# A change to a kernel

A Trainium2 kernel in raw Bass. Each change is traced through the code before it is run; then its result is given, and at the end why.

## The inputs

From the reference program:

~~~python
kernel_name = 'mk_macaron_d1_jaxref_r8_591c04'
~~~

The reference program's inputs, by name, type and shape:

~~~text
L0_attn_x: float32 [4, 512, 128]
L0_attn_Wa: float32 [128, 16]
L0_attn_ba: float32 [16]
L0_attn_We: float32 [128, 16]
L0_attn_be: float32 [16]
L0_attn_Wi: float32 [128, 128]
L0_attn_Wo: float32 [128, 128]
L0_attn_Wv: float32 [128, 128]
L0_attn_Wout: float32 [128, 128]
L0_attn_chi: float32 [16]
L0_attn_beta_p: float32 [16]
L0_attn_iv_p: float32 [16]
L0_attn_ov_p: float32 [16]
L0_ffn_gate_w: float32 [128, 8]
L0_ffn_Wg: float32 [8, 128, 256]
L0_ffn_Wu: float32 [8, 128, 256]
L0_ffn_Wd: float32 [8, 256, 128]
~~~

## The kernel

This version passes the check below. Parts that the changes do not touch are left out, as marked.

~~~python
import math
from contextlib import ExitStack
import concourse.bass as bass
from concourse import mybir
P = 128
F32 = mybir.dt.float32
F32R = mybir.dt.float32r
F16 = mybir.dt.float16
BF16 = mybir.dt.bfloat16
U32 = mybir.dt.uint32
I32 = mybir.dt.int32
ALU = mybir.AluOpType
ACT = mybir.ActivationFunctionType
AX = mybir.AxisListType
# ... lines 15 to 17 left out
class Steps:
    def __init__(self, eng, sem, turn=0, per=0):
        self.eng, self.sem, self.before, self.n, self.per = eng, sem, turn * per, 0, per
    def did(self, ins):
        self.n += 1
        ins.then_inc(self.sem, 1)
    def settle(self):
        self.eng.wait_ge(self.sem, self.before + self.n)
    def end_turn(self):
        assert self.n == self.per, (self.n, self.per)
def macaron_block(nc, x_in, Wa, ba, We, be, Wi, Wo, Wv, Wout, chi, beta_p, iv_p, ov_p, gate_w, Wg, Wu, Wd, out):
    B, S, D = x_in.shape
    H = Wa.shape[1]
    DH = D // H
    E, _, I = Wg.shape
    K = max(1, int(S / E * 2))
    C = S // P
    CL = C // 2
    T = B * C
    BE = B * E
    MI = I // P
    G = 4
    HG = H // G
    PARTS = 4
    ROWS = PARTS * DH
    TILE = P // 2
    MAX_ROW = TILE - 1
# ... lines 45 to 48 left out
    with ExitStack() as ctx:
        def sb(name, shape, dt=F32):
            return ctx.enter_context(nc.sbuf_tensor(name, shape, dt))
        def sem(name):
            return ctx.enter_context(nc.semaphore(name))
        ident = sb("ident", [P, P])
# ... lines 55 to 98 left out
        slot = sb("slot", [P, C, BE], F16)
# ... lines 100 to 105 left out
        part_hi = sb("part_hi", [P, 2, 2, S], F32R)
        part_lo = sb("part_lo", [P, 2, 2, S], F32R)
        v_end, g_end = T * (D + 2 * H), T * (D + 4 * H)
        vae_and_gates = sb("vae_and_gates", [P, g_end + T * 2 * H])
        vae = vae_and_gates[:, 0:v_end].rearrange("p (t f) -> p t f", t=T)
        gate_exp = vae_and_gates[:, v_end:g_end].rearrange("p (t f) -> p t f", t=T)
        gate_one = vae_and_gates[:, g_end:g_end + T * 2 * H].rearrange("p (t f) -> p t f", t=T)
        expression = sb("expression", [P, T, H])
        z_weight = sb("z_weight", [P, T, H])
        stacks = sb("stacks", [P, 2, G, PAIRS, S], F32R)
        q_stack, k_stack = stacks[:, 0], stacks[:, 1]
# ... lines 117 to 124 stand in the diff
        work = heads_out[0:2 * BE, :, 0:S // 2]
# ... lines 126 to 131 stand in the diff
        hidden = vae_and_gates[:, 0:2 * MI * B * K].rearrange("p (u m s) -> p u m s", u=2, m=MI)
        silu = heads_out
        wy_hi = part_hi[:].rearrange("p u q (b d) -> p u (q b) d", d=D)[:, :, 0:B]
        wy_lo = part_hi[:].rearrange("p u q (b d) -> p u (q b) d", d=D)[:, :, B:2 * B]
        moeT = combined[:].rearrange("p (b c) d -> p b (c d)", b=B)
# ... lines 137 to 139 left out
        parts_dram = nc.dram_tensor("parts_dram", [2, B, H, DH, PARTS, S], F32, kind="Internal").ap()
        k_rows_dram = nc.dram_tensor("k_rows_dram", [TILE - ROWS, G * PAIRS * S], F32, kind="Internal").ap()
        ps = ctx.enter_context(nc.psum_tensor("ps", [P, 8, 512], F32))
        consts_made = sem("consts_made")
        pool_consts = sem("pool_consts")
        ident_made = sem("ident_made")
        eps_made = sem("eps_made")
        attention_consts = sem("attention_consts")
        ones_row_made, k_rows_stored, k_rows_filled = sem("ones_row_made"), sem("k_rows_stored"), sem("k_rows_filled")
        x_loaded = [sem(f"x_loaded{b}") for b in range(B)]
        gate_loaded = sem("gate_loaded")
        attn_weights_loaded = sem("attn_weights_loaded")
        out_stored = sem("out_stored")
        def by(n, name):
            return [sem(f"{name}{i}") for i in range(n)]
        dve_norm, var_ready, std_ready = by(3, "dve_norm"), by(3, "var_ready"), by(3, "std_ready")
        xn_ready, xn_turned, xnT_ready = by(3, "xn_ready"), by(3, "xn_turned"), by(3, "xnT_ready")
        pool_halves, halves_ready = by(2, "pool_halves"), by(2, "halves_ready")
        logits_ready, dve_route, shifted_ready = by(2, "logits_ready"), by(2, "dve_route"), by(2, "shifted_ready")
        exp_ready, affinity_ready, affinity_turned = by(2, "exp_ready"), by(2, "affinity_ready"), by(2, "affinity_turned")
        threshold_ready, threshold_turned = by(2, "threshold_ready"), by(2, "threshold_turned")
        marks_ready, marks_counted, pool_facts, facts_ready = (
            by(2, "marks_ready"), by(2, "marks_counted"), by(2, "pool_facts"), by(2, "facts_ready"))
        slot_ready = by(2, "slot_ready")
        pick_ready, gathered, picked_ready = by(2, "pick_ready"), by(2, "gathered"), by(2, "picked_ready")
        facts_gathered, slot_facts_ready = by(2, "facts_gathered"), by(2, "slot_facts_ready")
        expert_loaded = [by(2, f"expert_loaded{l}_") for l in range(2)]
        w_hi_ready, w_lo_ready = by(2, "w_hi_ready"), by(2, "w_lo_ready")
        gate_up_done, silu_ready = by(2, "gate_up_done"), by(2, "silu_ready")
        hidden_ready = by(2, "hidden_ready")
        down_done = by(2, "down_done")
        down_copied, down_turned = by(2, "down_copied"), by(2, "down_turned")
        weighted_ready = by(2, "weighted_ready")
        place_ready = by(2, "place_ready")
        scatter_ready = by(2, "scatter_ready")
        scatter_done = by(2, "scatter_done")
# ... lines 176 to 182 stand in the diff
            sem("swap_ready"), sem("wout_swapped"), sem("dve_rot"), sem("act_rot"), sem("rot_ready"))
        stacks_loaded, max_rows_loaded = by(G, "stacks_loaded"), by(G, "max_rows_loaded")
        max_scores_ready = sem("max_scores_ready")
        max_taken = sem("max_taken")
        max_turned, max_rows_ready = sem("max_turned"), sem("max_rows_ready")
        scores_ready = sem("scores_ready")
        probs_ready = sem("probs_ready")
        probs_used = sem("probs_used")
# ... lines 191 to 217 stand in the diff
            return 2 + 2 * (n % 3)
        block = ctx.enter_context(nc.Block())
        @block.sync
        def _(sp):
            for b in range(B):
                sp.dma_start(x[:, b * C:(b + 1) * C, :], x_in[b].rearrange("(c p) d -> p c d", p=P)).then_inc(x_loaded[b], 16)
            sp.dma_start(gate_sb[:], gate_w).then_inc(gate_loaded, 16)
            def load_expert(l, e, u):
                sp.dma_start(w_gu[:, u:u + 1, 0, :], Wg.rearrange("e d i -> d e i")[:, bass.ds(e, 1), :]).then_inc(expert_loaded[l][u], 16)
                sp.dma_start(w_gu[:, u:u + 1, 1, :], Wu.rearrange("e d i -> d e i")[:, bass.ds(e, 1), :]).then_inc(expert_loaded[l][u], 16)
                sp.dma_start(wd_sb[:, u:u + 1], Wd.rearrange("e (m p) d -> p e m d", p=P)[:, bass.ds(e, 1)]).then_inc(expert_loaded[l][u], 16)
            load_expert(0, 0, 0)
            load_expert(0, 1, 1)
            for dst, src in ((wi_sb[:], Wi), (wo_sb[:], Wo), (wvae_sb[:, 0:D], Wv), (wvae_sb[:, D:D + H], Wa),
                             (wvae_sb[:, D + H:], We), (wout_sb[:], Wout),
                             (bias_row[:, D:D + H], ba.rearrange("(a h) -> a h", a=1).broadcast_to([P, H])),
                             (bias_row[:, D + H:], be.rearrange("(a h) -> a h", a=1).broadcast_to([P, H]))):
                sp.dma_start(dst, src).then_inc(attn_weights_loaded, 16)
            for n, param in enumerate((beta_p, iv_p, ov_p, chi)):
                each_row = param.rearrange("(h r a) -> h r a", r=1, a=1).broadcast_to([H, DH, 1])
                sp.dma_start(head_params[:, n:n + 1], each_row).then_inc(attn_weights_loaded, 16)
            sp.wait_ge(consts_made, 7)
            quarter_rows = k_rows_dram.rearrange("r (q n t) -> (r q) n t", q=4, t=S // 2)
            sp.dma_start(quarter_rows, zeros[:].bitcast(F32).unsqueeze(1).broadcast_to([P, 4, S // 2])).then_inc(k_rows_stored, 16)
            sp.wait_ge(k_rows_stored, 16)
            sp.wait_ge(ones_row_made, 1)
            sp.dma_start(k_rows_dram[TILE - ROWS - 1:TILE - ROWS].rearrange("r (a t) -> r a t", t=64),
                         ones_row[:].unsqueeze(1).broadcast_to([1, G * PAIRS * S // 64, 64])).then_inc(k_rows_stored, 16)
            def load_experts(l):
                with sp.Fori(1, E // 2) as i:
                    for u in range(2):
                        sp.wait_ge(down_done[l], 2 * i + (u - 1))
# ... lines 250 to 262 stand in the diff
                    for jj in range(2):
                        sp.dma_start(stack[TILE * jj:TILE * jj + ROWS, g].bitcast(F32),
                                     rows[g, jj, bass.ds(b, 1)].squeeze(0)).then_inc(stacks_loaded[g], 16)
# ... lines 266 to 273 stand in the diff
                sp.dma_start(k_stack[TILE * jj + ROWS:TILE * jj + TILE].bitcast(F32).rearrange("r g pp t -> r (g pp t)"),
# ... lines 275 to 282 stand in the diff
                load_stacks(0, g)
            load_max_rows(0, 0)
            store_parts(2)
            store_parts(3)
# ... lines 287 to 294 stand in the diff
                    sp.wait_ge(scores_ready, n * EXP_UNITS + 1)
                    load_stacks(b + 1, (step + 3) % G)
                    load_max_rows(n + 1, (step + 1) % G)
            for step in range(1, G - 1):
                load_max_rows((B - 1) * G + step + 1, step + 1)
            sp.wait_ge(down_done[0], E)
# ... lines 301 to 303 left out
            for b in range(B):
                sp.wait_ge(x_added[1], b + 1)
                sp.dma_start(out[b].rearrange("(c p) d -> p c d", p=P), x[:, b * C:(b + 1) * C, :]).then_inc(out_stored, 16)
            sp.wait_ge(out_stored, 16 * B)
        @block.gpsimd
        def _(pool):
# ... lines 310 to 312 left out
            nc.gpsimd.memset(ident[:], 0.0).then_inc(pool_consts, 1)
# ... lines 314 to 331 left out
            def attention_constants():
                nc.gpsimd.memset(bias_row[:, 0:D], 0.0).then_inc(pool_consts, 1)
                nc.gpsimd.memset(v_ext[:], 0.0).then_inc(pool_consts, 1)
                pool.wait_ge(pool_consts, 4)
                nc.gpsimd.memset(v_ext[:, :, :, :, DH + 1:DH + 2], 1.0).then_inc(attention_consts, 1)
# ... lines 337 to 343 left out
            def affinity_parts(l):
                parts = facts[:].rearrange("p (h cl) b e w -> p cl h (b e) w", cl=CL)
# ... lines 346 to 350 left out
                for n in range(3):
                    for cl in range(CL):
                        last = nc.gpsimd.tensor_copy(parts[:, cl, :, :, 2 + n], sources[n][:, cl])
                        last.then_inc(pool_facts[l] if n < 2 else facts_ready[l], 1)
                    if n < 2:
                        done += CL
                        pool.wait_ge(pool_facts[l], done)
                        for cl in range(CL):
                            nc.gpsimd.tensor_tensor(rest[:, n, cl], sources[n][:, cl], parts[:, cl, :, :, 2 + n], ALU.subtract).then_inc(pool_facts[l], 1)
                        done += CL
                        pool.wait_ge(pool_facts[l], done)
            def split_weights(l):
# ... lines 363 to 369 left out
                with pool.Fori(0, E // 2 - 1) as i:
                    for o in (2, 3):
                        split(i, o)
            halves(0)
            affinity_parts(0)
            split_weights(0)
# ... lines 376 to 393 stand in the diff
        @block.scalar
        def _(act):
            def root(n, b):
                t = slice(b * C, (b + 1) * C)
                act.wait_ge(var_ready[n], C * (b + 1))
                nc.scalar.activation(std[:, t], mean_var[:, t, 1], ACT.Sqrt, bias=norm_eps[:]).then_inc(std_ready[n], 1)
            def copy_xnT(n, b):
                act.wait_ge(xn_turned[n], b + 1)
                nc.scalar.copy(xnT[:, b, :], ps[:, b, :]).then_inc(xnT_ready[n], 1)
# ... lines 403 to 408 left out
            def round_weights(l, i, o):
# ... lines 410 to 413 left out
                nc.scalar.copy(w_hi[:, u].rearrange("p k i -> p (k i)"), w_gu[:, u].rearrange("p k i -> p (k i)")).then_inc(w_hi_ready[l], 1)
            def route(l):
# ... lines 416 to 421 left out
                for n in range(2 * B):
                    b, first = n // 2, 4 * (n % 2)
# ... lines 424 to 427 left out
            def experts(l):
# ... lines 429 to 433 left out
                def copy_down(i, o):
                    act.wait_ge(down_done[l], after(i, o, 1, 1))
                    nc.scalar.copy(down_out[:], ps[:, 6, :]).then_inc(down_copied[l], 1)
                silus(0, 0)
                with act.Fori(0, E // 2 - 1) as i:
# ... lines 439 to 453 left out
                copy_xnT(0, b)
            route(0)
            experts(0)
            def copy_qk_hi(b):
# ... lines 458 to 468 stand in the diff
            copy_qk_hi(0)
            root(1, 2)
            copy_xnT(1, 1)
            copy_xnT(1, 2)
# ... lines 473 to 477 left out
            copy_max_rows(0, 0)
            act.wait_ge(vae_ready, T // 2)
            nc.scalar.activation(gate_exp, vae[:, :, D:], ACT.Exp, scale=-1.0).then_inc(gate_exp_ready, 1)
            def copy_heads(n, slot):
# ... lines 482 to 497 stand in the diff
            with act.Fori(0, B - 1) as b:
                for step in range(1, G + 1):
                    attend(b, step, True, True)
            for step in range(1, G):
                attend(B - 1, step, True, step < G - 1)
# ... lines 503 to 513 left out
        def _(dve):
# ... lines 515 to 521 left out
            def norm_apply(n, b, steps):
# ... lines 523 to 526 left out
                for t in range(b * C, (b + 1) * C):
                    nc.vector.tensor_scalar(xn[:, t, :], x[:, t, :], mean_var[:, t, 0:1], rstd[:, t:t + 1],
                                            ALU.subtract, ALU.mult).then_inc(xn_ready[n], 1)
            def rotation_angles(steps):
# ... lines 531 to 548 left out
                nc.vector.tensor_scalar(hp[:, 9:10], hp[:, 7:8], math.pi / 2, None, ALU.add).then_inc(rot_ready, 1)
            def rotation_rows(steps):
# ... lines 551 to 562 left out
                nc.vector.scalar_tensor_tensor(out=w_rot[:], in0=ps[:, 7, 0:D], scalar=hp[:, 14:15], in1=w_rot[:],
                                               op0=ALU.mult, op1=ALU.add).then_inc(rot_ready, 1)
            def route(l):
                steps = Steps(dve, dve_route[l])
                logits = ps[:, 4, 0:T * E].rearrange("p (t e) -> p t e", e=E)
                sh, ex, af = (a[:].rearrange("p cl h b e -> p (cl h b) e") for a in (shifted, expo, affinity))
# ... lines 569 to 571 left out
                nc.vector.tensor_tensor(sh, logits, top[:].unsqueeze(2).broadcast_to([P, T, E]), ALU.subtract).then_inc(shifted_ready[l], 1)
# ... lines 573 to 577 left out
                nc.vector.tensor_tensor(af, ex, rtotal[:].unsqueeze(2).broadcast_to([P, T, E]), ALU.mult).then_inc(affinity_ready[l], 1)
# ... lines 579 to 597 left out
                nc.vector.tensor_copy(threshold_row[:], threshold[:].broadcast_to([BE, P])).then_inc(threshold_ready[l], 1)
# ... lines 599 to 602 left out
                for kind, op in enumerate((ALU.is_gt, ALU.is_equal)):
                    for h in range(2):
                        nc.vector.tensor_tensor(marks[:, kind, CL * h:CL * h + CL], aff[:, :, h],
                                                ps[:, 6, 0:BE].unsqueeze(1).broadcast_to([P, CL, BE]), op).then_inc(marks_ready[l], 1)
# ... lines 607 to 619 left out
                nc.vector.scalar_tensor_tensor(out=slot[:], in0=slot_before[:], scalar=1.0, in1=taken[:],
                                               op0=ALU.add, op1=ALU.mult).then_inc(slot_ready[l], 1)
# ... lines 622 to 629 left out
                nc.vector.tensor_reduce(indexT[:].rearrange("p b e -> p (b e)"), facts_by_slot[:, :, 0:2], AX.X, ALU.add).then_inc(slot_facts_ready[l], 1)
                nc.vector.tensor_reduce(gateT[:].rearrange("p b e -> p (b e)"), facts_by_slot[:, :, 2:5], AX.X, ALU.add).then_inc(slot_facts_ready[l], 1)
            def experts(l):
# ... lines 633 to 638 left out
                def gate_times_up(i, o):
                    u = o % 2
                    for m in range(MI):
                        dve.wait_ge(silu_ready[l], after(i, o, MI, m + 1))
                        dve.wait_ge(gate_up_done[l], after(i, o, 2 * MI, 2 * m + 2))
                        nc.vector.tensor_tensor(hidden[:, u, m, :], silu[:, m, :], ps[:, 5 - m, :], ALU.mult).then_inc(hidden_ready[l], 1)
                def weigh(i, o, before=True):
# ... lines 646 to 649 left out
                    nc.vector.tensor_tensor(weighted[:], ps[:, 7, :].rearrange("p (b d) -> p b d", b=B),
                                            gateT[:, :, bass.ds(2 * i + o, 1)].broadcast_to([P, B, D]), ALU.mult).then_inc(weighted_ready[l], 1)
# ... lines 652 to 662 left out
                with dve.Fori(0, E // 2 - 1) as i:
# ... lines 664 to 668 left out
            def add_moe(l, b):
                dve.wait_ge(moe_turned[l], b + 1)
                xs = x[:, b * C:(b + 1) * C, :].rearrange("p c d -> p (c d)")
                nc.vector.tensor_tensor(xs, xs, ps[:, 4 + b, :], ALU.add).then_inc(x_added[l], 1)
            def take_max(n, step, u):
                g = step % G
# ... lines 675 to 681 stand in the diff
            steps = Steps(dve, dve_norm[0])
            for b in range(B):
                dve.wait_ge(x_loaded[b], 16)
                norm_stats(0, b, steps)
                if b > 0:
                    norm_apply(0, b - 1, steps)
            norm_apply(0, B - 1, steps)
            route(0)
            experts(0)
            def split_qk_lo(b):
# ... lines 692 to 698 stand in the diff
                for w in range(2):
                    n = 2 * b + w
                    dve.wait_ge(vae_projected, n + 1)
                    nc.vector.tensor_tensor(vae[:, 2 * n:2 * n + 2, :], ps[:, 6 + w, 0:2 * (D + 2 * H)].rearrange("p (t f) -> p t f", t=2),
                                            bias_row[:].unsqueeze(1).broadcast_to([P, 2, D + 2 * H]), ALU.add).then_inc(vae_ready, 1)
            steps = Steps(dve, dve_norm[1])
# ... lines 705 to 720 left out
            take_maxima(0, range(MAX_UNITS))
            split_qk_lo(3)
            take_maxima(1, range(MAX_UNITS // 2))
            add_bias(3)
            take_maxima(1, range(MAX_UNITS // 2, MAX_UNITS))
            dve.wait_ge(gate_exp_ready, 1)
            nc.vector.tensor_scalar(gate_one, gate_exp, 1.0, None, ALU.add).then_inc(gate_one_ready, 1)
            dve.wait_ge(gate_one_ready, 1)
# ... lines 729 to 769 stand in the diff
            def add_attention(b):
                dve.wait_ge(attention_out, b + 1)
                xs = x[:, b * C:(b + 1) * C, :].rearrange("p c d -> p (c d)")
# ... lines 773 to 790 stand in the diff
            add_attention(3)
            norm_apply(2, 2, norm_steps)
            norm_apply(2, 3, norm_steps)
            route(1)
# ... lines 795 to 798 left out
        def _(pe):
            def chunk(c):
                return slice(c * P, (c + 1) * P)
            def turn_xn(n, b):
                for c in range(C):
                    pe.wait_ge(xn_ready[n], C * b + c + 1)
                    last = nc.tensor.transpose(ps[:, b, chunk(c)], xn[:, C * b + c, :], ident[:])
                last.then_inc(xn_turned[n], 1)
            def logits(l, b):
                pe.wait_ge(xnT_ready[2 * l], b + 1)
                for c in range(C):
                    col = ((c % CL * 2 + c // CL) * B + b) * E
                    last = nc.tensor.matmul(ps[:, 4, col:col + E], xnT[:, b, chunk(c)], gate_sb[:], start=True, stop=True)
                last.then_inc(logits_ready[l], 1)
            def route(l):
                pe.wait_ge(affinity_ready[l], 1)
                for cl in range(CL):
                    last = nc.tensor.transpose(ps[0:2 * BE, 5, chunk(cl)], affinity[:, cl].rearrange("p h b e -> p (h b e)"), ident[:])
                last.then_inc(affinity_turned[l], 1)
# ... lines 818 to 822 left out
                nc.tensor.transpose(ps[:, 6, 0:BE], threshold_row[:], ident[0:BE, 0:BE]).then_inc(threshold_turned[l], 1)
# ... lines 824 to 829 left out
                for lag in range(2, C + 1):
                    last = nc.tensor.matmul(before[:, :, lag:C + 1], ones[:], marks[:, :, 0:C + 1 - lag], start=False, stop=lag == C, skip_group_check=True)
                last.then_inc(marks_counted[l], 1)
                if l == 0:
                    pe.wait_ge(rot_ready, 2)
                for b in range(B):
# ... lines 836 to 838 left out
                    for hf in range(2):
# ... lines 840 to 842 left out
                        for c in range(C):
                            pe.wait_ge(pick_ready[l], C * b + c + 1)
                            for k, half in enumerate((xn_hi, xn_lo)):
                                last = nc.tensor.matmul(ps[:, pick_bank(n) + k, :], half[:, C * b + c, :], pick[:, b, c, 4 * hf:4 * hf + 4, :],
                                                        start=(c == 0), stop=(c == C - 1))
                        last.then_inc(gathered[l], 1)
                    for e in range(E):
                        col = 5 * (b * E + e)
                        for c in range(C):
                            last = nc.tensor.matmul(ps[:, 1, col:col + 5], pick[:, b, c, e, :], facts[:, c, b, e, :], start=(c == 0), stop=(c == C - 1))
                last.then_inc(facts_gathered[l], 1)
            def experts(l):
# ... lines 855 to 871 left out
                def down(i, o):
                    u = o % 2
                    pe.wait_ge(hidden_ready[l], after(i, o, MI, 2 * MI))
                    for m in range(MI):
                        last = nc.tensor.matmul(ps[:, 6, :], wd_sb[:, u, m, :], hidden[:, u, m, :], start=(m == 0), stop=(m == MI - 1))
                    last.then_inc(down_done[l], 1)
                def turn_down(i, o):
                    pe.wait_ge(down_copied[l], after(i, o, 1, 1))
                    pe.wait_ge(weighted_ready[l], after(i, o, 1, 1))
                    for b in range(B):
                        last = nc.tensor.transpose(ps[:, 7, chunk(b)], down_out[:, chunk(b)], ident[:])
                    last.then_inc(down_turned[l], 1)
                def scatter(i, o, final):
# ... lines 885 to 887 left out
                    for b in range(B):
                        nc.tensor.matmul(ps[:, b, :], wy_hi[:, u, b, :], place[:, u, b, :], start=False, stop=False, skip_group_check=True)
                        last = nc.tensor.matmul(ps[:, b, :], wy_lo[:, u, b, :], place[:, u, b, :], start=False, stop=final, skip_group_check=True)
                        if final:
                            last.then_inc(scattered[l], 1)
                    if not final:
                        last.then_inc(scatter_done[l], 1)
# ... lines 895 to 912 left out
                for b in range(B):
                    pe.wait_ge(moeT_ready[l], b + 1)
                    for c in range(C):
                        last = nc.tensor.transpose(ps[:, 4 + b, chunk(c)], moeT[:, b, chunk(c)], ident[:])
                    last.then_inc(moe_turned[l], 1)
# ... lines 918 to 926 left out
            def project_qk(b):
# ... lines 928 to 930 left out
                for qk, w in enumerate((wi_sb, wo_sb)):
                    if b > 0:
                        pe.wait_ge(qk_lo_ready, 2 * (b - 1) + qk + 1)
                    nc.tensor.matmul(ps[:, 4 + qk, :], w[:], xnT[:, b, :], start=True, stop=True).then_inc(qk_projected, 1)
            def project_vae(b):
# ... lines 936 to 938 left out
                for w in range(2):
                    if b > 0:
                        pe.wait_ge(vae_ready, 2 * (b - 1) + w + 1)
                    if b == 3 and w == 1:
                        pe.wait_ge(max_rows_ready, 1)
                    for c in range(2):
                        f = slice(c * (D + 2 * H), (c + 1) * (D + 2 * H))
                        last = nc.tensor.matmul(ps[:, 6 + w, f], xnT[:, b, chunk(2 * w + c)], wvae_sb[:], start=True, stop=True)
                    last.then_inc(vae_projected, 1)
# ... lines 948 to 954 left out
            turn_xn(1, 3)
            project_qk(2)
            project_vae(2)
            def max_scores(n, step, u):
# ... lines 959 to 979 stand in the diff
                if c == 0:
                    pe.wait_ge(values_ready, 2 * n + 2)
                    pe.wait_ge(heads_copied, n + 1)
                for j in range(HG):
# ... lines 984 to 995 stand in the diff
                pe.wait_ge(max_rows_loaded[g], (b + step // G) * 32 + 32)
                has_max = not last_batch or step < 2
                if has_max:
# ... lines 999 to 1010 stand in the diff
                            turn_combined(done)
                        if k % 4 == 2 and done < B - 1:
                            project_out(done)
                    if k == 1 and not first:
                        products(n - 1, (g - 1) % G, C - 1)
# ... lines 1016 to 1035 stand in the diff
            pe.wait_ge(vae_ready, 2 * B)
            pe.wait_ge(qk_lo_ready, 2 * B)
            attend(0, 0, first=True)
            with pe.Fori(0, B - 1) as b:
                for step in range(1, G + 1):
                    attend(b, step)
            def turn_combined(b):
                pe.wait_ge(heads_normed, G * (b + 1) + 1)
                if 0 < b < B - 1:
                    pe.wait_ge(combinedT_ready, b)
                for c in range(C):
                    last = nc.tensor.transpose(ps[:, TURN_BANK[b], chunk(c)], combined[:, C * b + c, :], ident[:])
                last.then_inc(combined_turned, 1)
            def project_out(b):
                pe.wait_ge(combinedT_ready, b + 1)
                if 0 < b < B - 1:
                    pe.wait_ge(x_attended, b)
                for c in range(C):
                    last = nc.tensor.matmul(ps[:, OUT_BANK[b], chunk(c)], combinedT[:, b, chunk(c)], w_rot[:], start=True, stop=True)
                last.then_inc(attention_out, 1)
# ... lines 1056 to 1062 stand in the diff
            turn_xn(2, 1)
            pe.wait_ge(x_attended, B)
            logits(1, 0)
            turn_xn(2, 2)
            logits(1, 1)
# ... lines 1068 to 1094 left out
~~~

## The check

Each version is built for the chip and then run in the instruction-level simulator with its race detector on. The run must end, and the outputs must be finite and agree with the reference within bounds. A version can fail by a data race, a semaphore race, a deadlock, NaN or inf, wrong values, a read of memory that it has not written, or a refusal by the build. The simulator fills memory that was never written with NaN and refuses most reads of bytes that still belong to an earlier tile.

## Change 1, to the kernel above

~~~diff
--- before.py
+++ after.py
@@ -117,8 +117,8 @@
         picked = stacks[:].rearrange("p n g q s -> p n (g q s)").rearrange("p n (e b s) -> p n e b s", e=E, b=B)
         place = sb("place", [P, 2, B, S], F32R)
         v_ext = sb("v_ext", [P, G, C, HG, VW])
-        neg_max = sb("neg_max", [P, G, C, HG])
-        max_rows = sb("max_rows", [HG, 2, S], F32R)
+        neg_max = sb("neg_max", [P, G, HG, C])
+        max_rows = sb("max_rows", [HG * C, 2, P], F32R)
         probs = sb("probs", [P, C, HG, S])
         pick = probs[:].rearrange("p k c s -> p (k c s)").bitcast(F16).rearrange("p (b c e s) -> p b c e s", b=B, c=C, e=E)
         heads_out = sb("heads_out", [P, 2, S])
@@ -126,6 +126,8 @@
         den_a = sb("den_a", [P, C, HG])
         den_b = sb("den_b", [P, C, HG])
         den_r = sb("den_r", [P, C, HG])
+        HEAD_COLS = DH + 2
+        turned = sb("turned", [P, C, HG, HEAD_COLS])
         combined = sb("combined", [P, T, D])
         combinedT = xnT
         picked_hi, picked_lo = picked[:, 0], picked[:, 1]
@@ -176,7 +178,7 @@
         scattered, moeT_ready = by(2, "scattered"), by(2, "moeT_ready")
         moe_turned, x_added = by(2, "moe_turned"), by(2, "x_added")
         qk_projected, qk_hi_ready, qk_lo_ready = sem("qk_projected"), sem("qk_hi_ready"), sem("qk_lo_ready")
-        hi_stored, lo_stored = ([by(2, f"{name}_stored{u}_") for u in range(2)] for name in ("hi", "lo"))
+        parts_stored = [by(2, f"parts_stored{u}_") for u in range(2)]
         vae_projected, vae_ready = sem("vae_projected"), sem("vae_ready")
         gate_exp_ready, gate_one_ready, gates_ready = sem("gate_exp_ready"), sem("gate_one_ready"), sem("gates_ready")
         swap_ready, wout_swapped, dve_rot, act_rot, rot_ready = (
@@ -191,27 +193,41 @@
         values_ready = sem("values_ready")
         heads_copied = sem("heads_copied")
         heads_turned = sem("heads_turned")
+        heads_taken = sem("heads_taken")
+        dens_summed, dens_ready, dens_inverted = sem("dens_summed"), sem("dens_ready"), sem("dens_inverted")
         dve_heads = sem("dve_heads")
         heads_normed = sem("heads_normed")
         combined_turned, combinedT_ready = sem("combined_turned"), sem("combinedT_ready")
         attention_out, x_attended = sem("attention_out"), sem("x_attended")
-        RING = 3
+        MAX_RING = 4
+        SCORE_BANKS = (4, 5, 7)
+        RING = len(SCORE_BANKS)
         head_starts = [(hidden_ready[l], MI) for l in range(2)] + [(weighted_ready[l], 1) for l in range(2)] + [
             (scatter_done[l], 2) for l in range(2)] + [
-            (max_taken, RING), (scores_ready, 1), (probs_ready, RING), (probs_used, C), (heads_copied, 1),
+            (max_taken, MAX_RING), (scores_ready, 1), (probs_ready, RING), (probs_used, C), (heads_copied, 1),
             (heads_turned, 2), (heads_normed, 1)]
         MAX_UNITS = HG * C
         EXP_UNITS = C * HG
         STACK_DMAS = 2 * 2 * 16
-        def ring_bank(step, u):
-            return (MAX_UNITS * step + u) % RING
+        MAX_SLOT, HEADS_SLOT = 2, 11
+        SLOTS = EXP_UNITS + 2
+        def score_slot(u):
+            return u + (u >= MAX_SLOT) + (u >= HEADS_SLOT - 1)
+        def score_bank(slot):
+            return SCORE_BANKS[slot % RING]
+        def max_bank(u):
+            return u % MAX_RING
+        def exps_before(slot):
+            back = slot - RING
+            if back < 0:
+                back += SLOTS
+                return back - 2 - EXP_UNITS + 1
+            return back - (back > MAX_SLOT) - (back > HEADS_SLOT) + 1
         def max_unit(u):
             return u // HG, (u + 1) % HG
-        def ring_wait(n, step, u, first_step):
-            return n * MAX_UNITS + (u + 1 + (RING - 1 if step == first_step and u == 0 else 0))
         TURN_BANK, OUT_BANK = (0, 0, 0, 4), (1, 1, 1, 5)
         HEADS_AT, TURN_AT = 3, 4
-        NORM_AT = 9
+        INVERT_AT = 13
         def after(i, o, per, more=0):
             return i * (2 * per) + (per * o + more)
         def pick_bank(n):
@@ -250,13 +266,13 @@
                         load_expert(l, 2 * i + u, u)
             load_experts(0)
             def store_parts(b):
-                for half, (parts, ready, stored) in enumerate(((part_hi, qk_hi_ready, hi_stored), (part_lo, qk_lo_ready, lo_stored))):
+                for half, (parts, ready) in enumerate(((part_hi, qk_hi_ready), (part_lo, qk_lo_ready))):
                     for qk in range(2):
                         blocks = parts_dram[qk, b].rearrange("h d (m n) t -> m n (h d) t", m=2)
                         sp.wait_ge(ready, 2 * b + qk + 1)
                         twice = blocks[half] if qk == 0 else blocks[:, half]
                         sp.dma_start(twice.rearrange("n r t -> r n t"),
-                                     parts[:, b % 2, qk, :].bitcast(F32).unsqueeze(1).broadcast_to([P, 2, S])).then_inc(stored[b % 2][qk], 16)
+                                     parts[:, b % 2, qk, :].bitcast(F32).unsqueeze(1).broadcast_to([P, 2, S])).then_inc(parts_stored[b % 2][qk], 16)
             def load_stacks(b, g):
                 for qk, stack in enumerate((q_stack, k_stack)):
                     rows = parts_dram[qk].rearrange("b (g pp jj) d a t -> g jj b (d a) pp t", g=G, pp=PAIRS)
@@ -266,8 +282,9 @@
             def load_max_rows(n, g):
                 sp.wait_ge(max_rows_ready, n + 1)
                 for jj in range(2):
-                    sp.dma_start(q_stack[TILE * jj + MAX_ROW:TILE * jj + TILE, g].bitcast(F32),
-                                 max_rows[2 * jj:2 * jj + 2, g % 2, :].bitcast(F32)).then_inc(max_rows_loaded[g], 16)
+                    row = q_stack[TILE * jj + MAX_ROW:TILE * jj + TILE, g]
+                    sp.dma_start(row.bitcast(F32).rearrange("r pp (c t) -> r (pp c) t", c=C),
+                                 max_rows[2 * C * jj:2 * C * (jj + 1), g % 2, :].bitcast(F32)).then_inc(max_rows_loaded[g], 16)
             sp.wait_ge(k_rows_stored, 32)
             sp.wait_ge(gate_up_done[0], 2 * MI * E)
             for jj in range(2):
@@ -275,8 +292,7 @@
                              k_rows_dram).then_inc(k_rows_filled, 16)
             store_parts(0)
             for qk in range(2):
-                sp.wait_ge(hi_stored[0][qk], 16)
-                sp.wait_ge(lo_stored[0][qk], 16)
+                sp.wait_ge(parts_stored[0][qk], 32)
             load_stacks(0, 0)
             store_parts(1)
             for g in range(1, G):
@@ -287,8 +303,7 @@
             load_max_rows(1, 1)
             for u in range(2):
                 for qk in range(2):
-                    sp.wait_ge(hi_stored[u][qk], 16 * B // 2)
-                    sp.wait_ge(lo_stored[u][qk], 16 * B // 2)
+                    sp.wait_ge(parts_stored[u][qk], 32 * B // 2)
             with sp.Fori(0, B - 1) as b:
                 for step in range(1, G + 1):
                     n = b * G + step
@@ -376,18 +391,35 @@
             attention_constants()
             pool.wait_ge(attention_consts, 1)
             pool.wait_ge(gates_ready, 2)
-            def extend_values(b):
+            def extend_values(b, g):
+                heads = slice(g * HG, (g + 1) * HG)
+                ex = expression[:, bass.ds(b * C, C), heads].unsqueeze(3)
+                v = vae[:, bass.ds(b * C, C), g * HG * DH:(g + 1) * HG * DH].rearrange("p c (j d) -> p c j d", d=DH)
+                nc.gpsimd.tensor_tensor(v_ext[:, g, :, :, 0:DH], v, ex.broadcast_to([P, C, HG, DH]), ALU.mult).then_inc(values_ready, 1)
+                nc.gpsimd.tensor_copy(v_ext[:, g, :, :, DH:DH + 1], ex).then_inc(values_ready, 1)
+            def sum_dens(b, g):
+                n = b * G + g
+                pool.wait_ge(heads_taken, n + 1)
+                zw = z_weight[:, bass.ds(b * C, C), g * HG:(g + 1) * HG]
+                nc.gpsimd.tensor_tensor(den_a[:], turned[:, :, :, DH + 1], zw, ALU.mult).then_inc(dens_summed, 1)
+                pool.wait_ge(dens_summed, n + 1)
+                nc.gpsimd.tensor_tensor(den_b[:], turned[:, :, :, DH], den_a[:], ALU.add).then_inc(dens_ready, 1)
+            def norm_heads(b, g):
+                pool.wait_ge(dens_inverted, b * G + (g + 1))
+                dst = combined[:, bass.ds(b * C, C), g * HG * DH:(g + 1) * HG * DH].rearrange("p c (j d) -> p c j d", j=HG)
+                nc.gpsimd.tensor_tensor(dst, turned[:, :, :, 0:DH], den_r[:].unsqueeze(3).broadcast_to([P, C, HG, DH]),
+                                        ALU.mult).then_inc(heads_normed, 1)
+            for g in range(G):
+                extend_values(0, g)
+            with pool.Fori(0, B - 1) as b:
                 for g in range(G):
-                    if not isinstance(b, int):
-                        pool.wait_ge(probs_used, b * (C * G) + (C * (g - G) + 2 * C))
-                    heads = slice(g * HG, (g + 1) * HG)
-                    ex = expression[:, bass.ds(b * C, C), heads].unsqueeze(3)
-                    v = vae[:, bass.ds(b * C, C), g * HG * DH:(g + 1) * HG * DH].rearrange("p c (j d) -> p c j d", d=DH)
-                    nc.gpsimd.tensor_tensor(v_ext[:, g, :, :, 0:DH], v, ex.broadcast_to([P, C, HG, DH]), ALU.mult).then_inc(values_ready, 1)
-                    nc.gpsimd.tensor_copy(v_ext[:, g, :, :, DH:DH + 1], ex).then_inc(values_ready, 1)
-            extend_values(0)
-            with pool.Fori(1, B) as b:
-                extend_values(b)
+                    sum_dens(b, g)
+                    pool.wait_ge(probs_used, b * (C * G) + (C * g + 2 * C))
+                    extend_values(b + 1, g)
+                    norm_heads(b, g)
+            for g in range(G - 1):
+                sum_dens(B - 1, g)
+                norm_heads(B - 1, g)
             halves(1)
             affinity_parts(1)
             split_weights(1)
@@ -458,11 +490,11 @@
                 for qk in range(2):
                     act.wait_ge(qk_projected, 2 * b + qk + 1)
                     if b >= 2:
-                        act.wait_ge(hi_stored[b % 2][qk], 16 * (b // 2))
+                        act.wait_ge(parts_stored[b % 2][qk], 32 * (b // 2))
                     nc.scalar.copy(part_hi[:, b % 2, qk, :], ps[:, 4 + qk, :]).then_inc(qk_hi_ready, 1)
             def copy_max_rows(n, slot):
                 act.wait_ge(max_turned, n + 1)
-                nc.scalar.copy(max_rows[:, slot, :], ps[0:HG, 7, :]).then_inc(max_rows_ready, 1)
+                nc.scalar.copy(max_rows[:, slot, :], ps[0:HG * C, score_bank(MAX_SLOT), 0:P]).then_inc(max_rows_ready, 1)
             root(1, 0)
             copy_xnT(1, 0)
             root(1, 1)
@@ -482,16 +514,23 @@
                 act.wait_ge(probs_used, n * C + 2 * C)
                 act.wait_ge(heads_turned, n + 1)
                 nc.scalar.copy(heads_out[:, slot, :], ps[:, 6, :]).then_inc(heads_copied, 1)
+            def take_heads(n):
+                act.wait_ge(heads_turned, n + 3)
+                act.wait_ge(heads_normed, n + 1)
+                heads = ps[:, score_bank(HEADS_SLOT), :].rearrange("p (c j w) -> p c j w", c=C, j=HG)
+                nc.scalar.copy(turned[:], heads[:, :, :, 0:HEAD_COLS]).then_inc(heads_taken, 1)
             def attend(b, step, has_before, has_next):
                 n, g = b * G + step, step % G
                 for u in range(EXP_UNITS):
                     act.wait_ge(scores_ready, n * EXP_UNITS + (u + 2))
                     if u % HG == 0:
                         act.wait_ge(probs_used, n * C + (u // HG + 1))
-                    nc.scalar.activation(probs[:, u // HG, u % HG, :], ps[:, RING + ring_bank(step, u), :],
+                    nc.scalar.activation(probs[:, u // HG, u % HG, :], ps[:, score_bank(score_slot(u)), :],
                                          ACT.Exp, scale=SCORE_SCALE).then_inc(probs_ready, 1)
-                    if u == 2 and has_next:
+                    if u == MAX_SLOT - 1 and has_next:
                         copy_max_rows(n + 1, (g + 1) % 2)
+                    if u == HEADS_SLOT - 2 and has_before:
+                        take_heads(n - 1)
                     if u == HEADS_AT and has_before:
                         copy_heads(n - 1, (g - 1) % 2)
             attend(0, 0, False, True)
@@ -675,7 +714,7 @@
                 qt, j = max_unit(u)
                 dve.wait_ge(max_scores_ready, n * MAX_UNITS + (u + 1))
                 col = 2 * (j % 2) + j // 2
-                nc.vector.tensor_reduce(neg_max[:, g, qt, col:col + 1], ps[:, ring_bank(step, u), :], AX.X, ALU.max, negate=True).then_inc(max_taken, 1)
+                nc.vector.tensor_reduce(neg_max[:, g, col, qt:qt + 1], ps[:, max_bank(u), :], AX.X, ALU.max, negate=True).then_inc(max_taken, 1)
             def take_maxima(n, units):
                 for u in units:
                     take_max(n, n, u)
@@ -692,7 +731,7 @@
                 for qk in range(2):
                     dve.wait_ge(qk_hi_ready, 2 * b + qk + 1)
                     if b >= 2:
-                        dve.wait_ge(lo_stored[b % 2][qk], 16 * (b // 2))
+                        dve.wait_ge(parts_stored[b % 2][qk], 32 * (b // 2))
                     nc.vector.tensor_tensor(part_lo[:, b % 2, qk, :], ps[:, 4 + qk, :], part_hi[:, b % 2, qk, :].bitcast(F32),
                                             ALU.subtract).then_inc(qk_lo_ready, 1)
             def add_bias(b):
@@ -729,41 +768,33 @@
             nc.vector.reciprocal(expression[:], gate_one[:, :, H:]).then_inc(gates_ready, 1)
             nc.vector.tensor_scalar(z_weight[:], gate_one[:, :, 0:H], SUM_EPS, None, ALU.mult).then_inc(gates_ready, 1)
             dve.wait_ge(gates_ready, 2)
-            def norm_heads(b, g, steps, between=lambda: None):
+            def invert_dens(n):
+                dve.wait_ge(dens_ready, n + 1)
+                nc.vector.reciprocal(den_r[:], den_b[:]).then_inc(dens_inverted, 1)
+            def norm_heads(b, g, steps):
                 n = b * G + g
                 dve.wait_ge(heads_turned, n + 3)
-                o = ps[:, 7, :].rearrange("p (c j w) -> p c j w", c=C, j=HG)
+                o = ps[:, score_bank(HEADS_SLOT), :].rearrange("p (c j w) -> p c j w", c=C, j=HG)
                 zw = z_weight[:, bass.ds(b * C, C), g * HG:(g + 1) * HG]
                 steps.did(nc.vector.tensor_tensor(den_a[:], o[:, :, :, DH + 1], zw, ALU.mult))
-                between()
                 steps.settle()
                 steps.did(nc.vector.tensor_tensor(den_b[:], o[:, :, :, DH], den_a[:], ALU.add))
-                between()
                 steps.settle()
                 steps.did(nc.vector.reciprocal(den_r[:], den_b[:]))
-                between()
                 steps.settle()
                 dst = combined[:, bass.ds(b * C, C), g * HG * DH:(g + 1) * HG * DH].rearrange("p c (j d) -> p c j d", j=HG)
                 nc.vector.tensor_tensor(dst, o[:, :, :, 0:DH], den_r[:].unsqueeze(3).broadcast_to([P, C, HG, DH]),
                                         ALU.mult).then_inc(heads_normed, 1)
-            def attend(b, step, steps, has_max):
+            def attend(b, step):
                 n = b * G + step
-                units = iter(range(MAX_UNITS) if has_max else ())
-                def take(count):
-                    for _ in range(count):
-                        u = next(units, None)
-                        if u is not None:
-                            take_max(n + 2, step + 2, u)
-                take(NORM_AT)
-                if step > 0:
-                    norm_heads(b, step - 1, steps, lambda: take(1))
-                take(MAX_UNITS)
-            attend(0, 0, None, True)
+                for u in range(MAX_UNITS):
+                    take_max(n + 2, step + 2, u)
+                    if u == INVERT_AT and step > 0:
+                        invert_dens(n - 1)
+            attend(0, 0)
             with dve.Fori(0, B - 1) as b:
-                steps = Steps(dve, dve_heads, b, 3 * G)
                 for step in range(1, G + 1):
-                    attend(b, step, steps, True)
-                steps.end_turn()
+                    attend(b, step)
             def copy_combined(b):
                 dve.wait_ge(combined_turned, b + 1)
                 nc.vector.tensor_copy(combinedT[:, b, :], ps[:, TURN_BANK[b], :]).then_inc(combinedT_ready, 1)
@@ -773,18 +804,19 @@
                 nc.vector.tensor_tensor(xs, xs, ps[:, OUT_BANK[b], :], ALU.add).then_inc(x_attended, 1)
                 dve.wait_ge(x_attended, b + 1)
                 norm_stats(2, b, norm_steps)
-            steps = Steps(dve, dve_heads, B - 1, 3 * G)
+            steps = Steps(dve, dve_heads)
             norm_steps = Steps(dve, dve_norm[2])
-            attend(B - 1, 1, steps, True)
+            attend(B - 1, 1)
             copy_combined(0)
             add_attention(0)
             copy_combined(1)
-            norm_heads(B - 1, 1, steps)
+            invert_dens((B - 1) * G + 1)
             add_attention(1)
             copy_combined(2)
             add_attention(2)
-            norm_heads(B - 1, 2, steps)
+            invert_dens((B - 1) * G + 2)
             norm_apply(2, 0, norm_steps)
+            dve.wait_ge(heads_normed, B * G)
             norm_heads(B - 1, 3, steps)
             copy_combined(3)
             norm_apply(2, 1, norm_steps)
@@ -959,21 +991,26 @@
                 g = step % G
                 qt, j = max_unit(u)
                 rows, pp = slice(TILE * (j % 2), TILE * (j % 2) + MAX_ROW), j // 2
-                pe.wait_ge(max_taken, ring_wait(n, step, u, 3))
-                nc.tensor.matmul(ps[:, ring_bank(step, u), :], q_stack[rows, g, pp, chunk(qt)], k_stack[rows, g, pp, :],
+                pe.wait_ge(max_taken, n * MAX_UNITS + (u + 1))
+                nc.tensor.matmul(ps[:, max_bank(u), :], q_stack[rows, g, pp, chunk(qt)], k_stack[rows, g, pp, :],
                                  start=True, stop=True).then_inc(max_scores_ready, 1)
-            def turn_max(n, g, normed):
-                pe.wait_ge(max_taken, n * MAX_UNITS + (MAX_UNITS + RING))
-                if normed is not None:
-                    pe.wait_ge(heads_normed, normed)
-                for qt in range(C):
-                    last = nc.tensor.transpose(ps[0:HG, 7, chunk(qt)], neg_max[:, g, qt, :], ident[:])
-                last.then_inc(max_turned, 1)
-            def scores(n, step, u):
+            def turn_max(n, g, step=None):
+                pe.wait_ge(max_taken, n * MAX_UNITS + (MAX_UNITS + MAX_RING))
+                if step is not None:
+                    pe.wait_ge(probs_ready, (n - 1) * EXP_UNITS + (exps_before(MAX_SLOT) + RING))
+                of_heads = neg_max[:, g].rearrange("p h c -> p (h c)")
+                nc.tensor.transpose(ps[0:HG * C, score_bank(MAX_SLOT), 0:P], of_heads, ident[:]).then_inc(max_turned, 1)
+            def scores(n, step, u, has_before, has_next):
                 g, c, j = step % G, u // HG, u % HG
-                pe.wait_ge(probs_ready, ring_wait(n, step, u, 1))
+                slot = score_slot(u)
+                if slot - RING == MAX_SLOT and has_next:
+                    pe.wait_ge(max_rows_ready, n + 2)
+                elif slot - RING == HEADS_SLOT and has_before:
+                    pe.wait_ge(heads_taken, n)
+                else:
+                    pe.wait_ge(probs_ready, n * EXP_UNITS + (exps_before(slot) + RING))
                 rows, pp = slice(TILE * (j % 2), TILE * (j % 2) + TILE), j // 2
-                nc.tensor.matmul(ps[:, RING + ring_bank(step, u), :], k_stack[rows, g, pp, chunk(c)], q_stack[rows, g, pp, :],
+                nc.tensor.matmul(ps[:, score_bank(slot), :], k_stack[rows, g, pp, chunk(c)], q_stack[rows, g, pp, :],
                                  start=True, stop=True).then_inc(scores_ready, 1)
             def products(n, g, c):
                 pe.wait_ge(probs_ready, n * EXP_UNITS + (HG * c + HG + RING))
@@ -984,12 +1021,11 @@
                     last = nc.tensor.matmul(ps[32 * j:32 * j + 32, 6, :], v_ext[:, g, c, j, :], probs[:, c, j, :],
                                             start=(c == 0), stop=(c == C - 1))
                 last.then_inc(probs_used, 1)
-            def turn_heads(n, g, rows):
+            def turn_heads(n, g, exps):
                 pe.wait_ge(heads_copied, n + 2)
-                pe.wait_ge(max_rows_ready, rows)
-                pe.wait_ge(heads_normed, n + 1)
+                pe.wait_ge(probs_ready, exps + RING)
                 for qt in range(C):
-                    last = nc.tensor.transpose(ps[:, 7, chunk(qt)], heads_out[:, g % 2, chunk(qt)], ident[:])
+                    last = nc.tensor.transpose(ps[:, score_bank(HEADS_SLOT), chunk(qt)], heads_out[:, g % 2, chunk(qt)], ident[:])
                 last.then_inc(heads_turned, 1)
             def attend(b, step, first=False, last_batch=False):
                 g, n = step % G, b * G + step
@@ -999,12 +1035,14 @@
                     pe.wait_ge(stacks_loaded[(g + 2) % G], (b + (step + 2) // G) * STACK_DMAS + STACK_DMAS)
                 has_next = not last_batch or step < G - 1
                 for k in range(MAX_UNITS // 2):
-                    scores(n, step, 2 * k)
+                    scores(n, step, 2 * k, not first, has_next)
                     if has_max:
                         max_scores(n + 2, step + 2, 2 * k)
-                    scores(n, step, 2 * k + 1)
+                    scores(n, step, 2 * k + 1, not first, has_next)
+                    if has_max:
+                        max_scores(n + 2, step + 2, 2 * k + 1)
                     if k == 0 and has_next:
-                        turn_max(n + 1, (g + 1) % G, None if first else n)
+                        turn_max(n + 1, (g + 1) % G, step)
                     if last_batch and step > 1:
                         done = 2 * (step - 2) + k // 4
                         if k % 4 == 0 and done < B - 1:
@@ -1016,20 +1054,18 @@
                     if k in (3, 5, 7):
                         products(n, g, k // 2 - 1)
                     if not first and k == TURN_AT:
-                        turn_heads(n - 1, g - 1, n + (2 if has_next else 1))
-                    if has_max:
-                        max_scores(n + 2, step + 2, 2 * k + 1)
+                        turn_heads(n - 1, g - 1, n * EXP_UNITS + exps_before(HEADS_SLOT))
             def first_maxima(n, units):
                 pe.wait_ge(stacks_loaded[n], STACK_DMAS)
                 for u in units:
                     max_scores(n, n, u)
             pe.wait_ge(xnT_ready[1], B)
             pe.wait_ge(k_rows_filled, 32)
-            first_maxima(0, range(RING))
+            first_maxima(0, range(MAX_RING))
             project_qk(3)
-            first_maxima(0, range(RING, MAX_UNITS))
+            first_maxima(0, range(MAX_RING, MAX_UNITS))
             pe.wait_ge(vae_ready, 2 * 3)
-            turn_max(0, 0, None)
+            turn_max(0, 0)
             first_maxima(1, range(MAX_UNITS // 2))
             project_vae(3)
             first_maxima(1, range(MAX_UNITS // 2, MAX_UNITS))
@@ -1056,7 +1092,7 @@
             for step in range(1, G):
                 attend(B - 1, step, last_batch=True)
             products(B * G - 1, G - 1, C - 1)
-            turn_heads(B * G - 1, G - 1, B * G)
+            turn_heads(B * G - 1, G - 1, B * G * EXP_UNITS)
             turn_xn(2, 0)
             turn_combined(3)
             project_out(3)
~~~

### Trace

1. The diff, in order.
 - `neg_max` becomes [P,G,HG,C] and `max_rows` becomes [HG*C,2,P] F32R. `turned` [P,C,HG,HEAD_COLS] is new.
 - `hi_stored`/`lo_stored` merge into `parts_stored[u][qk]`, shared by two DMAs per batch.
 - New semaphores are `heads_taken`, `dens_summed`, `dens_ready`, `dens_inverted`.
 - The max ring is banks 0-3. The score ring is banks 4, 5, 7 with 18 slots (16 scores, max turn at slot 2, heads turn at slot 11).
 - SP: `store_parts`, `load_max_rows` (row split by c) and the waits on `parts_stored`.
 - Pool: `sum_dens`, `norm_heads`, and `extend_values` moved into the batch loop.
 - ACT: `copy_max_rows`, `take_heads`. DVE: `invert_dens`, a shorter `attend`, the tail.
 - PE: `max_scores`, `turn_max`, `scores`, `turn_heads`, `first_maxima`.

2. Constants. G=4, C=4 (S=512, four 128 chunks), B=4, HG=4, H=16, D=128, DH=8, PAIRS=2. MAX_UNITS=EXP_UNITS=16, SLOTS=18, 18 mod 3 = 0, so slot→bank repeats each step. SBUF growth: `turned` is 4·4·10·4 = 640 B; `max_rows` shrinks from 4096 B to 1024 B per partition. Space falls.

3. `score_slot(u)`: u + (u>=2) + (u>=10). u=0,1→0,1; u=2..9→3..10; u=10..15→12..17. Slots 2 and 11 are free. Banks: slot 2→7, slot 11→SCORE_BANKS[2]=7.

4. `exps_before(slot)`: the number of exps of this step that must be done before reuse.
 - slot 0: back=15, 15−2−16+1=−2. Slot 15 holds u=13, so 14 exps of the previous step, i.e. −2. Right.
 - slot 1: −1, slot 16, u=14. slot 2: 0, slot 17, u=15. Right.
 - slot 3: back 0→1. slot 4→2. slot 5: back=2, the max slot, special if has_next; otherwise 2−0−0+1=3, meaning exp u=2, later than needed.
 - slot 6: back 3→3 (u=2 done =3). slot 11: back 8→8 (slot 8 is u=7). slot 12: back 9→9. slot 13: back 10→10. slot 14: special if has_before, else 11−1+1=11 (u=10).
 - slot 17: back 14→14−2+1=13 (slot 14 is u=12). Right.

5. Fallback of slot 5 (u=4) without has_next: wait `probs_ready` for 3 exps; exp u=2 needs score u=2, slot 3, issued before. Closes. Fallback slot 14 (u=12), first attend: 11 exps needs scores through u=10. ACT exp u waits `scores_ready` at n*16+u+2, base head start 1, so u+1 scores. Closes.

6. Head starts: `max_taken` has MAX_RING=4. PE wait `max_taken >= n*16+u+1`: with head start 4, u−3 taken, so unit u−4 finished. 16 mod 4=0, so banks rotate. `turn_max` waits n*16+16+4: all of n taken. `probs_ready` head start RING=3, `+RING` matches everywhere: `products` adds RING.

7. Does the max transpose at attend k==0 fit? PE order at k=0: score 0, max 0, score 1, max 1, turn_max(n+1). The wait inside is `probs_ready >= (n+1-1)*16+exps_before(2)+3` = 16n+3: all exps of step n−1. Bank 7's previous user is u=15. Right. `max_taken` for n+1: 16(n+1)+20: DVE took n+1 in its attend for step n−1. The DVE follows. Closes. The initial `turn_max(0,0)` uses bank 7, where project_vae also writes (6+w).

8. Bank 7 at the start: before `turn_max(0,0)`, `vae_ready >= 6` means batches 0..2 read from 6 and 7. After it, project_vae(3) w=1 waits `max_rows_ready >= 1`. Then attend(0,0) waits `vae_ready >= 8` and `qk_lo_ready >= 8` for banks 4, 5. Bank 6 is `products`' output, also covered.

9. First maxima: earlier banks 0-2 for max; now 0-3. `first_maxima(0, range(4))` is preceded by `xnT_ready[1] >= B`, so ACT finished reading ps[:,0..3]. Good: bank 3 of xnT copying is b=3. project_qk(3) uses banks 4, 5 only. Then units 4.. wait `max_taken` 5 up; DVE `take_maxima(0, all)` precedes split_qk_lo(3). PE has project_qk(3) issued after four units; its waits are on `qk_lo_ready` of b=2, done earlier. Closes.

10. `max_rows` layout: `neg_max[:,g]` flattened (h c) → 16 columns; transposed to 16 rows × 128. Row = col*4+qt. `col = 2*(j%2)+j//2`, j%2=jj, j//2=pp: rows 8jj+4pp+c. The DMA reads rows 8jj..8jj+8, and the destination `r (pp c) t` with r=1 row. Destination [1,8,128], source [8,128] of `max_rows[..., g%2, :]`. Shapes differ in rank: "r pp (c t) -> r (pp c) t" keeps r=1, giving [1, 8, 128] against [8,128]. The former code had destination `q_stack[row:row+1, g]` [1,2,512] against source [2,512], likewise ranks 3 and 2, and passed. The element counts match in order, and (pp, c) merge uniformly in the destination (stride 128 each). Partition step on the source is dim 0. Closes.

11. `max_rows` slot reuse: `copy_max_rows(n+1,(g+1)%2)` overwrites slot of n−1. PE step n−1 waited `max_rows_loaded` before scores; ACT's exps of n−1 waited on those scores. The ordering chain holds transitively: copy n+1 occurs after exp u=1 of step n.

12. q_stack row overwrite: load_max_rows(n+1) writes row 63 of group g+1. Last reads are scores of step n−3, finished. Max matmuls read only 0:MAX_ROW=63 rows. load_stacks writes rows 0..31 of a group (ROWS=32). Unchanged apart from this.

13. `parts_stored[u][qk]` is incremented by two DMAs (hi and lo), both of batch b. Is any wait meetable by differing increments? Waits: ACT/DVE for b>=2 at 32*(b//2)=32, full value of batches 0/1. Batch 2's stores can be issued only after `qk_hi_ready` of batch 2, which ACT increments after its own wait at 32. But batch 2's hi store is gated by ACT's wait; does DVE's wait at 32 see it? `split_qk_lo(2)` waits `qk_hi_ready` first, then `parts_stored >= 32`. In `split_qk_lo(3)`, which waits in the same order, SP may in between issue the hi store of batch 3, incrementing the same semaphore to 33..48 while DVE is yet to wait for 32. The value 32 was reached before ACT wrote part_hi, so the wait is already satisfied by full increments; 48 also satisfies it. Data is ordered via ACT's wait, then `qk_hi_ready`. The detector's definition asks whether an increment is unordered with a wait: for batch 3, DVE's wait at 32 is unordered with the later increment, but its threshold is surely already met. A monotone ge wait does that throughout the kernel, e.g. `x_added`. Within a batch the two DMAs share the semaphore but only the full sum 32 is awaited. The Trainium skill's DMA page warns of two in-flight DMAs on one semaphore when an intermediate count is awaited; here 32 or 64 are full totals.

14. SP `load_stacks(0,0)` needs parts of b=0, wait 32 both qk. Final wait 64 per u, qk. Each batch gives 32 per qk. Closes; `load_stacks(0,g)` for other g read other bytes of the same batch 0.

15. Heads: `turn_heads(n-1, g-1, n*16+8)` at k=4, after scores 8, 9 and products? At k=4 scores u=9 is slot 10. turn_heads waits `heads_copied >= n-1+2` = n+1, minus head start 1 → n copied; `probs_ready` 16n+8+3: u=7's exp. Slot 11's predecessor in bank 7 is slot 8 = u 7. Right. ACT copy_heads at u==3, waits `probs_used` n*4 (n−1's all four products with head start C). PE products(n−1,3) issued at k==1. Closes. For g=0, `heads_out[:, (g-1)%2]` gives −1%2=1, consistent.

16. ACT take_heads(n−1) after exp u=9: waits `heads_turned >= n+2`, head start 2 → n turned. `heads_normed >= n`, head start 1 → n−1 normed, i.e. heads 0..n−2, so `turned` is free. PE at u=12 (slot 14) waits `heads_taken >= n`. take_heads has index n−1, count n. No cycle: take_heads needs turn_heads at k=4, before u=12; exp u=9 needs score 9, issued. Score u=10, 11 need exps 9, 10 (slot 12→9, slot 13→10): exp 9 counted u=8, 9. Exp u=9 precedes take_heads. Fine.

17. Pool: sum_dens waits `heads_taken >= n+1`; `dens_summed` n+1; den_b; DVE invert waits `dens_ready n+1`; Pool norm waits `dens_inverted n+1`. den_a overwrite n+1 by Pool after its own earlier read: den_b(n) before, norm n waited on dens_inverted which follows den_b. den_r overwritten by DVE n+1 after dens_ready n+1, which follows heads_taken n+1, which waits heads_normed of n. Closes. `dens_summed` and `dens_ready` in Fori: counts are linear in b.

18. Pool extend_values(b+1,g) waits `probs_used` 16b+4g+8, minus 4 → 4(4b+g+1): products of n complete. Does it delay norm_heads? products(n,3) run at k=1 of step n+1, and heads n are taken later. Fine. PE waits `values_ready >= 2n+2` at step n.

19. DVE: invert_dens(n−1) after u=13 in step n. Needs heads n−1 taken at ACT u=9 of step n, requiring PE k=4. Max units 0..13 (k≤6) are taken before. PE could stall on max_taken for units 14+... unit 14 waits unit 10 taken; unit 15 unit 11. The next step's max 0 needs 12, max 1 needs 13. The DVE stall on Pool depends only on ACT/PE k=4. Pool extends wait is on products n−1, done. No cycle.

20. Combined write by Pool and the tail. `attend(B-1,1)` gives invert(12). Then copy_combined(0), invert(13), invert(14). PE step 2 of the last batch: k=0 turn_combined(0), waits `heads_normed >= 5` (batch 0). Banks 0, 1: max ring users ended at step 1 (units for n+2=15). turn_combined(0) writes bank 0 after `max_taken`? The last max unit in bank 0 is u=12 of n=15, bank 1 u=13. Step 2, k=0: turn_max(n+1=15) waits `max_taken` 15·16+20, all taken, issued just before in k=0. project_out comes later. Closes.

21. DVE order: attend(B−1,1) invert(12) needs take_heads(12) in ACT step 13. Good. copy_combined(0) needs PE step 14 k=0; add_attention(0) needs project_out(0) at k=2; copy_combined(1) needs turn_combined(1) at k=4; then invert(13), needing take_heads(13) at ACT u=9 of step 14. PE at k=4: `turn_combined(1)` waits heads_normed >=9 and `combinedT_ready >= 1`; it precedes or follows turn_heads without need of invert(13). Then PE project_out(1) at k=6 needs combinedT 2 and x_attended 1. DVE held on invert(13): PE u=12 waits take_heads(13), which waits heads_normed of 12 — inverted. Then step 15: turn_combined(2) k=0 needs x... `heads_normed >= 13`: batch 2's last, n=11. take_heads(14) waits heads_normed of 13: DVE invert(13) is before add_attention(1). Good. copy_combined(2), add_attention(2): project_out(2) at k=2, done=2 when k//4=0. invert(14) next, after u=9. Good.

22. DVE tail: `heads_normed >= B*G`=16 minus 1 → 15 normed by Pool; then DVE norm_heads(3,3) waits heads_turned 18 → 16. It writes den_a, den_b, den_r after Pool's last use. `turn_heads` final waits `probs_ready` 16·16+3, all exps; bank 7 earlier taken. DVE's increment makes 17 = G*4+1, which `turn_combined(3)` waits. Bank 7 read by the DVE precedes later writers; the following PE turn_xn(2,·) is in banks 0-3.

23. `steps = Steps(dve, dve_heads)` starts at 0; dve_heads is otherwise unused. Counts 1,2,3. Good. Pool operands are SBUF only; `z_weight`, `expression` reads follow `gates_ready >= 2`.

24. Bank 0/1 xn turns: turn_xn(2,0) writes bank 0 after add_attention/copy reads; visible order is via the xn_ready wait: norm_apply(2,0) follows copy_combined(2) on DVE. Unchanged in effect. halves(1) on Pool now follows norm_heads(3,2), no wait on DVE's tail beyond its own unseen waits.

25. Weighing: the riskiest new access is PE overwriting bank 7 after the turned heads; `pe.wait_ge(heads_taken, n)` closes it. The shared `parts_stored` semaphore is the remaining concern, and full totals are awaited. The forecast is a pass.

Verdict before the run: it passes the check (chance of passing: 73 in 100).

### Result

The version passed the check. It also gave the right result on a Trainium2 chip.

## Why change 1 passed

A near version failed with a data race:

~~~text
RaceCondition: Single-core race (core 0)
WRITE(den_r) without proper synchronization with prior op READ(den_r) which is Pool instruction #123, but this WRITE is only synchronized with Pool instructions through #122.
Prior Instruction I-636 :  PL TensorTensor wait:S[dens_inverted]>=15 out=[dt.float32@combined_set+1600:[[2048, 128], [128, 4], [1, 32]]] in=[dt.float32@turned_set:[[160, 128], [10, 16], [1, 8]], dt.float32@den_r_set:[[16, 128], [1, 16], [0, 8]]] op=AluOpType.mult  update:S[heads_normed]++1
Current Instruction I-2544 : DVE Reciprocal wait:S[dve_heads]>=2 out=[dt.float32@den_r_set:[[16, 128], [1, 16]]] in=[dt.float32@den_b_set:[[16, 128], [1, 16]]]  update:S[dve_heads]++1
~~~

From that version to this one:

~~~diff
--- before.py
+++ after.py
@@ -817,4 +817,5 @@
             invert_dens((B - 1) * G + 2)
             norm_apply(2, 0, norm_steps)
+            dve.wait_ge(heads_normed, B * G)
             norm_heads(B - 1, 3, steps)
             copy_combined(3)
~~~

The easiest place to break is the hand-over of `den_r` at the end. Change 1 moves the normalising multiply to Pool for heads n = 0 to 14, while head 15 stays on DVE in `norm_heads(B - 1, 3, steps)`, whose reciprocal writes the same `den_r`.

Pool's last read of it is `norm_heads(B - 1, 2)`, gated by `dens_inverted` at 14 + 1 = 15, the wait the message prints. DVE's other wait there, `heads_turned` at 15 + 3 = 18, does not cover that read: `take_heads(14)` waits only for `heads_normed` 15, which is head 13. DVE's knowledge of Pool likely stops at the `den_b` add signalled by `dens_ready`, which would be the message's #122.

`dve.wait_ge(heads_normed, B * G)` closes it. The value is 16: head start 1 plus 15 Pool multiplies, so it passes only after the last one. Without that line the near version failed on exactly this pair: I-636, Pool's multiply reading `den_r`, against I-2544, DVE's reciprocal writing it.

The rule, from the message, is that the write must be synchronized with the other engine's earlier read. In the loop `take_heads` supplies that order, because it waits for the previous head's normalisation before the next inversion can start. In the kernel before change 1, DVE alone read and wrote `den_r`.

The trace in hindsight. Step 22 decided the real risk: it counts `heads_normed >= B*G` as 15 Pool normalisations and concludes that DVE writes `den_r` "after Pool's last use". Step 17 gives the loop's order through `take_heads`. 

Step 25 calls the bank 7 overwrite the riskiest access; the near run shows that the tail's `den_r` was a tighter place, which step 22 had closed.

The result settles the doubt in steps 13 and 25 about two DMAs sharing `parts_stored`, and the deadlock arguments of steps 19 to 21 for this run. Step 23's "otherwise unused" for `dve_heads` and step 24's remark on `halves(1)` rest partly on left-out lines.

To carry over. When work on a shared scratch buffer moves to another engine but the last iteration stays on the old one, check that the old engine's final write waits for the other engine's last read; the chain that orders the loop may stop one iteration short.
